# A change to a kernel

A Trainium2 kernel in raw Bass. Each change is traced through the code before it is run; then its result is given, and at the end why.

## The inputs

From the reference program:

~~~python
kernel_name = 'mk_lm_tower_d1_tok_ids256_r4_a0cb89'
~~~

The reference program's inputs, by name, type and shape:

~~~text
x: int32 [8, 512]
L0_tok_emb: float32 [64, 128]
L0_tok_W_upd: float32 [128, 128]
L0_tok_b_upd: float32 [128]
L0_tok_W_f: float32 [128, 128]
L0_tok_b_f: float32 [128]
L0_tok_decay_param: float32 [1]
L0_tok_norm_g: float32 [128]
L0_tok_norm_b: float32 [128]
L0_tok_cms_ln_g: float32 [4, 128]
L0_tok_cms_ln_b: float32 [4, 128]
L0_tok_cms_W1: float32 [4, 128, 512]
L0_tok_cms_b1: float32 [4, 512]
L0_tok_cms_W2: float32 [4, 512, 128]
L0_tok_cms_b2: float32 [4, 128]
L0_tok_head_W: float32 [128, 64]
L0_tok_head_b: float32 [64]
L0_attn_t: float32 [4]
L0_attn_w_qkv: float32 [64, 384]
L0_attn_mem_kv: float32 [2, 4, 32, 4]
L0_attn_w_out: float32 [128, 64]
L0_attn_b_out: float32 [64]
L0_attn_g_out: float32 [64]
L0_attn_g_pre: float32 [64]
L0_ffn_gamma: float32 [64]
L0_ffn_beta: float32 [64]
L0_ffn_Wr: float32 [64, 8]
L0_ffn_br: float32 [8]
L0_ffn_W1: float32 [8, 64, 128]
L0_ffn_b1: float32 [8, 128]
L0_ffn_W2: float32 [8, 128, 64]
L0_ffn_b2: float32 [8, 64]
~~~

## The kernel

This version passes the check below. Parts that the changes do not touch are left out, as marked.

~~~python
import concourse.bass as bass
from concourse import mybir
from contextlib import ExitStack
fp32 = mybir.dt.float32
fp32r = mybir.dt.float32r
i32 = mybir.dt.int32
u32 = mybir.dt.uint32
ALU = mybir.AluOpType
ACT = mybir.ActivationFunctionType
AX = mybir.AxisListType
P = 128
B, S, V = 8, 512, 64
NT = S // P
# ... lines 14 to 16 left out
HEADS, DH, NMEM = 4, 32, 4
E = 8
EPS = 1e-5
FREE = 1
SKEW = 4
LEAD = 6
GATES_AT = (4, 8, 20, 26, 32, 46, 54)
REPEATS = 3
FILLERS = (3, 3, 0, 1, 2, 1, 0, 2)
AHEAD = 5
SPREAD_BY_PE = 3
HALF = B // 2
HEAD_BANK = (7, 6)
HIDDEN_BANK = (4, 0)
EARLY_HEADS = 5
FIRST_LAP = -B - 1
W1_BANK = (0, 5, 4, 5)
POOL_ROWS = (3, 4, 5, 7)
W2_ORDER = (3, 0, 1, 2)
TOKC = B
C_BUPD, C_BF, C_NG, C_NB = 0, 1, 2, 3
C_LNG, C_LNB, C_B2 = 4, 8, 12
C_B1 = 16
C_GPRE, C_GAMMA, C_BETA = 32, 33, 34
C_EB1 = 35
C_MK = 43
NCOL = 47
R_HEADB, R_BOUT, R_GOUT, R_BR, R_DECAY = 0, 64, 128, 192, 200
NROW = 201
K_ID, K_CEN, K_BLK, K_II, K_BACK8, K_VOC, K_SEL, K_HALF = 0, 128, 256, 384, 448, 456, 457, 465
# ... lines 47 to 52 stand in the diff
def place_in(n):
    return n if n < 4 else 2 * n - 4
def place_ffn(j):
    return 2 * j + 5 if j < 3 else B + j
def q_bank(b):
    return 6 if b < 7 else 1
def product_bank(b):
    return 7 if b < 7 else 5
def ez_bank(b):
    return 6 if b < 4 else 1
def logits_bank(p):
    return 1 if p else 6
# ... lines 65 to 70 stand in the diff
def last_use(n, bank_of):
    return max((k for k in range(n) if bank_of(k) == bank_of(n) and not alone(k)), default=None)
def whole(n):
    return n in WHOLE
def alone(n):
    return n in ALONE
def alone_before(n):
    return sum(alone(k) for k in range(n))
def gated(n):
    return sum(not alone(k) for k in range(n))
def split(n):
    return not whole(n) and not alone(n)
def rounded(n):
# ... lines 84 to 89 stand in the diff
    return sum(lo_by_dve(k) for k in range(n))
class Own:
    def __init__(self, engine, semaphore):
        self.engine, self.semaphore, self.n = engine, semaphore, 0
    def inc(self, instruction):
        instruction.then_inc(self.semaphore, 1)
        self.n += 1
        return self.n
    def wait(self, value):
        self.engine.wait_ge(self.semaphore, value)
def build(nc, tok_in, emb_in, wupd_in, wf_in, w1_in, w2_in, headw_in, cols_in, rows_in, cons_in,
          wqkv_in, wout_in, memv_in, wr_in, ew1_in, ew2_in, eb2_in, out_hbm):
    ctx = ExitStack()
    with ctx:
        def sb(name, shape, dt=fp32):
            return ctx.enter_context(nc.sbuf_tensor(name, shape, dt))
        def sem(name):
            return ctx.enter_context(nc.semaphore(name))
        x = sb("x", [P, B, S])
        w_all = sb("w_all", [P, L, 2, F, 2, P])
        hid = sb("hid", [P, 2, F, S])
        hid_hi = sb("hid_hi", [P, 2, F, S], fp32r)
        hid_lo = sb("hid_lo", [P, 2, F, S], fp32r)
        xn = sb("xn", [P, 2, S])
        xn_hi = sb("xn_hi", [P, 2, S], fp32r)
        xn_lo = sb("xn_lo", [P, 2, S], fp32r)
        hh = sb("hh", [P, 2, B, NT * D2])
        cols = sb("cols", [P, NCOL])
        rows = sb("rows", [P, NROW])
        cons = sb("cons", [P, NCON])
# ... lines 120 to 130 left out
        scratch = sb("scratch", [P, 8, S])
        rstd_row = sb("rstd_row", [P, 4, S])
        w2_raw = rstd_row
# ... lines 134 to 159 left out
        ew2 = sb("ew2", [P, E, 2, D2], fp32r)
        wr_raw = sb("wr_raw", [P, E])
        wr_g = sb("wr_g", [P, E])
        wr = sb("wr", [P, 2, E], fp32r)
        w2_whole = sb("w2_whole", [P, len(WHOLE_EXPERTS), P])
        eb2_raw = sb("eb2_raw", [4 * E, D2])
        eb2_hi = sb("eb2_hi", [4 * E, D2], fp32r)
        eb2_lo = sb("eb2_lo", [4 * E, D2])
        eb2_mix = sb("eb2_mix", [4 * E, D2])
        eb2 = sb("eb2", [P, P], fp32r)
        sel = sb("sel", [P, E], fp32r)
        br_fold = sb("br_fold", [P, E])
        eb1_fold = sb("eb1_fold", [P, E])
        bout_share = sb("bout_share", [P, 2 * D2])
        gate_half = sb("gate_half", [P, len(ALONE) // 2, NT, 2])
        st0 = sb("st0", [P, B, NT, 6])
        mv0 = sb("mv0", [P, B, NT, 2])
        ew1_g = sb("ew1_g", [P, E * P])
        sr_in = sb("sr_in", [P, B, 2, NT])
        sr = sb("sr", [P, B, 2, NT])
        ezf = sb("ezf", [P, 2, NT * D2])
        qT = sb("qT", [P, 2, S])
        osq = sb("osq", [P, 2, NT * D2])
        osum = sb("osum", [P, 2, NT])
        e2o = sb("e2o", [P, 2, NT])
        r2 = sb("r2", [P, 2, NT])
        st1 = sb("st1", [P, 2, NT, 6])
        mv1 = sb("mv1", [P, 2, NT, 2])
        h1v = sb("h1v", [P, 2, 2, NT])
# ... lines 189 to 194 stand in the diff
        def two_rows(space, first, width):
            return space[:, first:first + 2 * width].rearrange("p (k n) -> p k n", k=2)
        xc = two_rows(scratch[:, 3, :], 0, NT * D2)
        zf = two_rows(scratch[:, 4, :], 0, NT * D2)
        zst = two_rows(weights_space, L * 2 * F * P, NT * 2 * D2)
        q_sb = x
        v_sb, kT = rstd_row[:, 0:2, :], rstd_row[:, 2:4, :]
        kexp = two_rows(scratch_space, 0, KEXP)
        ctm = two_rows(scratch_space, 2 * KEXP, P)
        memT = sb("memT", [P, 2, P])
        mx_sb = sb("mx_sb", [P, 4, P])
        zt = xn_hi
        qmax = sb("qmax", [P, 2, NT * HEADS])
        qsum = sb("qsum", [P, 2, NT * HEADS])
        qrec = sb("qrec", [P, 2, NT * HEADS])
        kstat = sb("kstat", [P, 2, 6])
        R = B * NT
        zst1 = two_rows(ew1_raw[:, :], 0, S)
        lg, eq1, oh1, eq2, oh2, wgt = (scratch[:, n // 2, n % 2 * R * E:(n % 2 + 1) * R * E]
                                       .rearrange("p (r e) -> p r e", e=E) for n in range(6))
        w_pad = w_all[:, 0:2, :, :, :, :].rearrange("p l w f h n -> p (l w f h) n")
        top = sb("top", [P, 8, R])
        def group(p):
            first, count = GROUPS[p]
            return slice(first * NT, (first + count) * NT)
        def group_size(p):
            return GROUPS[p][1] * NT
        z_all = hid_hi[:, :, :, :].rearrange("p a f s -> p (a f s)")
        wT_all = hid_lo[:, :, :, :].rearrange("p a f s -> p (a f s)")
        NHG, NSLOT = 8, 6
        hw_hi = weights_space[:, 5120:5120 + NSLOT * S].bitcast(fp32r)
        y_sb = scratch[:, 5:7, :]
        def hg(s):
            return hid[:, 0, s, :] if s < 4 else x[:, s - 2, :]
        def hw(s):
            return hid[:, 1, s, :] if s < 4 else x[:, s - 4, :]
        def hw_lo(s):
            if s < 4:
                return (xn_hi, xn_lo)[s // 2][:, s % 2, :]
            return weights_space[:, 4096 + (s - 4) * S:4096 + (s - 3) * S].bitcast(fp32r)
        ps = ctx.enter_context(nc.psum_tensor("ps", [P, 8, 512], fp32))
        bank = [ps[:, n, :] for n in range(8)]
        YB, TB, BB = 4, 6, 7
        def parts_of_row(b):
            return (slice(0, S),) if b < B - 1 else (slice(0, S // 2), slice(S // 2, S))
        def sum_bank(b, k):
            return bank[6 + b % 2] if b < B - 1 else bank[6 * k]
        ld = {n: sem("ld_" + n) for n in
              ("cons", "cols", "rows", "emb", "wupd", "wf", "w1", "w2", "headw", "wqkv", "wout",
# ... lines 244 to 259 left out
        wqkv_ready, late_weights = sem("wqkv_ready"), sem("late_weights")
        onehot_dve, onehot_pool = sem("onehot_dve"), sem("onehot_pool")
        decay_done, looked_up = sem("decay_done"), sem("looked_up")
        decay_copied, scanned, pre_ready = sem("decay_copied"), sem("scanned"), sem("pre_ready")
        x_t, stats_ready, rstd_ready = sem("x_transposed"), sem("stats_ready"), sem("rstd_ready")
        rstd_stored, rstd_loaded = sem("rstd_stored"), sem("rstd_loaded")
        rstd_bc, normed, x_ready = sem("rstd_broadcast"), sem("normed"), sem("x_ready")
        x0_ready, memory_looked_up = sem("x0_ready"), sem("memory_looked_up")
        xhi_ready, xlo_ready = sem("xhi_ready"), sem("xlo_ready")
        mm1_done, gelu_done = sem("mm1_done"), sem("gelu_done")
        hhi_ready, hlo_ready, mm2_done = sem("hhi_ready"), sem("hlo_ready"), sem("mm2_done")
        head_done, h0_ready, mv0_ready = sem("head_done"), sem("h0_ready"), sem("mv0_ready")
        sr_ready, xc_ready = sem("sr_ready"), sem("xc_ready")
        z_ready, zhi_ready, zlo_ready = sem("z_ready"), sem("zhi_ready"), sem("zlo_ready")
        res_ready = sem("residual_ready")
        z_t, zt_ready = sem("z_transposed"), sem("zt_ready")
        k_done, qv_done = sem("k_done"), sem("qv_done")
        kmax_ready, kexp_ready, v_ready = sem("kmax_ready"), sem("kexp_ready"), sem("v_ready")
        qsub_ready, qexp_ready, qn_ready = sem("qsub_ready"), sem("qexp_ready"), sem("qn_ready")
        k_t, kt_ready, q_t, qt_ready = sem("k_t"), sem("kt_ready"), sem("q_t"), sem("qt_ready")
        ctx_done, ctm_ready, m_done, m_ready = (sem("ctx_done"), sem("ctm_ready"), sem("m_done"),
                                                sem("m_ready"))
        o_done, osq_ready, osum_ready, r2_ready = (sem("o_done"), sem("osq_ready"), sem("osum_ready"),
                                                   sem("r2_ready"))
        h1_ready, mv1_ready, s1_ready = sem("h1_ready"), sem("mv1_ready"), sem("s1_ready")
        ez_ready, ezhi_ready, ezlo_ready = sem("ez_ready"), sem("ezhi_ready"), sem("ezlo_ready")
        ez_t, ezt_ready, eza_ready = sem("ez_t"), sem("ezt_ready"), sem("eza_ready")
        logits_taken = sem("logits_taken")
        router_done, gap_ready, gate_tanh = sem("router_done"), sem("gap_ready"), sem("gate_tanh")
        gates_ready, gates_t, gates_copied = sem("gates_ready"), sem("gates_t"), sem("gates_copied")
# ... lines 290 to 295 stand in the diff
        yt_done, out_ready = sem("yt_done"), sem("out_ready")
        stored = [sem("stored0"), sem("stored1")]
        def alone_out(n):
            half = (n - ALONE[0]) % 2 * (S // 2)
            return bank[1 if n >= E else 6][:, half:half + S // 2]
        def per_tile(ap, width):
            return ap.unsqueeze(2).broadcast_to([P, NT, width])
        def tiles(ap, width=D2):
            return ap.rearrange("p (t c) -> p t c", c=width)
        def row64(first):
            return rows[:, first:first + D2].unsqueeze(1).broadcast_to([P, NT, D2])
        def o_view(b):
            return bank[product_bank(b)].rearrange("p (w t c) -> p w t c", w=2, t=NT)
        qv_view = ps[:, 2:4, :].rearrange("p a n -> p (a n)").rearrange("p (t w c) -> p t w c", t=NT, w=2)
        block = ctx.enter_context(nc.Block())
        @block.sync
        def _(sp):
            def load(name, dst, src):
                sp.dma_start(dst, src).then_inc(ld[name], 16)
            def load_tokens(c):
                piece = slice(c * (B * S // TOKC), (c + 1) * (B * S // TOKC))
                sp.dma_start(toks[:, piece], tok_in[piece].partition_broadcast(P)).then_inc(ld_tok[c], 16)
            load("cons", cons[:, :], cons_in)
            load("emb", emb2, emb_in)
            load("wupd", wupd, wupd_in)
            load("cols", cols[:, :], cols_in)
            load("rows", rows[:, :], rows_in.partition_broadcast(P))
            load("wf", wf, wf_in)
            for c in range(3):
                load_tokens(c)
            load("w1", w1_raw.rearrange("p l n -> p (l n)"), w1_in)
            for c in range(3, 5):
                load_tokens(c)
            load("w2", w2_raw[:, :, :].rearrange("p l n -> p (l n)"), w2_in)
            for c in range(5, TOKC):
                load_tokens(c)
            load("headw", headw[:, :], headw_in)
            load("wqkv", wqkv_raw[:, :], wqkv_in)
            load("wout", wout[:, 0:D2], wout_in)
            load("memv", memv[:, :], memv_in)
            load("wr", wr_raw[:, :], wr_in)
            load("ew1", ew1_raw[:, :], ew1_in)
            load("ew2", ew2_raw[:, :, :].rearrange("p e n -> p (e n)"), ew2_in)
            load("eb2", eb2_raw[:, :], eb2_in)
            for j in range(SPREAD_BY_PE, L * B):
                slot = j % 4
                if j < SPREAD_BY_PE + L:
                    sp.wait_ge(w2_lo_ready, j - SPREAD_BY_PE + 1)
                sp.wait_ge(rstd_ready, B + j + 1)
                sp.dma_start(roots_hbm[slot].rearrange("(p t) -> p t", t=NT), rstd[:, slot, :]).then_inc(rstd_stored, 16)
# ... lines 346 to 357 stand in the diff
        def _(pool):
            own = Own(pool, own_pool)
            pool.memset(two[:, :], 2.0)
            pool.memset(eps_row[:, :], EPS)
            pool.memset(mhalf[:, :], -0.5).then_inc(mhalf_set, 1)
            def w2_lo(i):
                l = W2_ORDER[i]
                pool.wait_ge(w2_hi_ready, i + 1)
                pool.tensor_tensor(w_all[:, l, 1, :, 1, :].bitcast(fp32r),
                                   w2_raw[:, l, :].rearrange("p (f n) -> p f n", f=F),
                                   w_all[:, l, 1, :, 0, :], ALU.subtract).then_inc(w2_lo_ready, 1)
            def inverse_root_of_input(n):
                place = place_in(n)
                pool.wait_ge(stats_ready, place + 1 + FREE)
                v = own.inc(pool.tensor_scalar(var_x[:, n, :], squares_sum[:, n, :], 1.0 / D, EPS, ALU.mult, ALU.add))
                own.wait(v)
                pool.tensor_tensor(rstd[:, place % 4, :], var_x[:, n, :], mhalf[:, 0:NT],
                                   ALU.pow).then_inc(rstd_ready, 1)
            def inverse_root_of_row(n, slot):
                pool.wait_ge(stats_ready, n + 1 + FREE)
                st, vi = stats6[:, slot, :, :], var_in[:, slot, :, :]
                own.inc(pool.tensor_tensor(vi[:, 0, :], st[:, :, 1], st[:, :, 4], ALU.subtract))
                v = own.inc(pool.tensor_tensor(vi[:, 1, :], st[:, :, 2], st[:, :, 5], ALU.add))
                own.wait(v)
                v = own.inc(pool.tensor_scalar(vi[:, 1, :], vi[:, 1, :], 4.0 / D, 4.0 * EPS, ALU.mult, ALU.add))
                own.inc(pool.tensor_tensor(vi[:, 0, :], vi[:, 0, :], vi[:, 0, :], ALU.mult))
                own.wait(v + 1)
                v = own.inc(pool.tensor_tensor(vi[:, 2, :], vi[:, 0, :], vi[:, 1, :], ALU.add))
                own.wait(v)
                v = own.inc(pool.tensor_tensor(vi[:, 0, :], vi[:, 2, :], mhalf[:, 0:NT], ALU.pow))
                own.wait(v)
                pool.tensor_tensor(rstd[:, slot, :], vi[:, 0, :], two[:, 0:NT], ALU.mult).then_inc(rstd_ready, 1)
            def one_hot(n):
                pool.wait_ge(ld_tok[n], 16)
                pool.tensor_scalar(onehot[:, n * S:(n + 1) * S], toks[:, n * S:(n + 1) * S], vocab_id, None,
# ... lines 393 to 433 left out
            def residual_base(b):
# ... lines 435 to 437 left out
                v = own.inc(pool.tensor_tensor(tiles(xc[:, b % 2, :]), tiles(xc[:, b % 2, :]),
                                               per_tile(sr[:, b, 1, :], D2), ALU.mult))
                own.wait(v)
                pool.tensor_tensor(h0[:, b, :], h0[:, b, :], xc[:, b % 2, :], ALU.add).then_inc(res_ready, 1)
            def output_norm(b, k):
                pool.wait_ge(osum_ready, b + 1)
                v = own.inc(pool.tensor_scalar(e2o[:, k, :], osum[:, k, :], 1.0 / D2, 1e-24 / D2, ALU.mult, ALU.max))
                own.wait(v)
                pool.tensor_tensor(r2[:, k, :], e2o[:, k, :], mhalf[:, 0:NT], ALU.pow).then_inc(r2_ready, 1)
            def expert_norm(b, k):
                pool.wait_ge(mv1_ready, b + 1)
                mv, vi = mv1[:, k, :, :], h1v[:, k, :, :]
                v = own.inc(pool.tensor_scalar(vi[:, 0, :], mv[:, :, 1], 1.0 + EPS, EPS * EPS, ALU.mult, ALU.add))
                own.inc(pool.tensor_scalar(vi[:, 1, :], mv[:, :, 0], -1.0, None, ALU.mult))
# ... lines 452 to 454 left out
                pool.tensor_tensor(s1_shift[:, k, :], vi[:, 1, :], s1[:, k, :], ALU.mult).then_inc(s1_ready, 1)
            pool.wait_ge(ld["ew2"], 16)
            for k, e in enumerate(WHOLE_EXPERTS):
                pool.tensor_copy(w2_whole[:, k, 0:D2], ew2_raw[:, e, :]).then_inc(whole_ready, 1)
            pool.memset(w2_whole[:, :, D2:P], 0.0).then_inc(whole_ready, 1)
# ... lines 460 to 476 left out
            def hidden_lo(n):
                slot = n % NSLOT
                pool.wait_ge(hwhi_act, rounded(n + 1))
                pool.tensor_tensor(hw_lo(slot), hw(slot), hw_hi[:, slot * S:(slot + 1) * S].bitcast(fp32),
                                   ALU.subtract).then_inc(hwlo_pool, 1)
            for n in range(UNITS):
# ... lines 483 to 495 left out
        def _(act):
            act.preload_act_table(ACT.Gelu)
            act.wait_ge(ld["rows"], 16)
            act.activation(small[:, 0:1], rows[:, R_DECAY:R_DECAY + 1], ACT.Tanh, scale=0.5).then_inc(tanh_done, 1)
# ... lines 500 to 630 left out
            def exp_k(b, k):
                act.wait_ge(kmax_ready, b + 1)
                act.activation(kexp[:, k, 0:S], bank[4 * k + 1], ACT.Exp, bias=kstat[:, k, 1:2],
                               accum_out=kstat[:, k, 2:3])
                act.activation(kexp[:, k, S:S + NMEM], cols[:, C_MK:C_MK + NMEM], ACT.Exp,
# ... lines 636 to 668 left out
            def expert_z_turned(b):
                act.wait_ge(ez_t, b + 1)
                act.activation(z_all[:, b * S:(b + 1) * S], bank[ez_bank(b)], ACT.Copy).then_inc(eza_ready, 1)
# ... lines 672 to 675 left out
            def copy_gates(b):
                act.wait_ge(gates_t, b + 1)
                act.activation(wT_all[:, b * S:(b + 1) * S], bank[gates_bank(b)], ACT.Copy,
                               scale=0.5).then_inc(gates_copied, 1)
            def copy_sum(b):
                act.wait_ge(y_done, b + 1)
                for part in parts_of_row(b):
                    act.activation(y_sb[:, b % 2, part], bank[6 + b % 2][:, part], ACT.Copy).then_inc(y_copied, 1)
            def gelu(n):
                act.wait_ge(e1_done, n + 1)
                if n >= NHG and alone(n - NHG):
                    act.wait_ge(alone_done, alone_before(n - NHG + 1))
                elif n >= NHG:
                    act.wait_ge(hw_ready, gated(n - NHG + 1))
                act.activation(hg(n % NHG), bank[HIDDEN_BANK[n % 2]], ACT.Gelu,
                               bias=eb1_fold[:, n % E:n % E + 1]).then_inc(eg_done, 1)
            def hidden_hi(n):
                slot = n % NSLOT
                act.wait_ge(hw_ready, gated(n + 1))
                act.activation(hw_hi[:, slot * S:(slot + 1) * S], hw(slot), ACT.Copy).then_inc(hwhi_act, 1)
# ... lines 696 to 734 left out
            for n in range(UNITS + SKEW + 2):
                m, u = divmod(n, E)
                if u == SKEW + 1 and n >= E:
                    copy_sum(m - 1)
                if n + LEAD < UNITS:
                    gelu(n + LEAD)
                if 1 <= n <= UNITS and split(n - 1):
# ... lines 742 to 769 left out
                if n in GATES_AT:
                    copy_gates(GATES_AT.index(n) + 1)
        @block.vector
        def _(dve):
# ... lines 774 to 786 left out
            own.inc(dve.tensor_scalar(small[:, 1:2], small[:, 0:1], 0.5, 0.5, ALU.mult, ALU.add))
            own.inc(dve.tensor_scalar(small[:, 2:3], small[:, 0:1], -0.5, 0.5, ALU.mult, ALU.add))
            v = own.inc(dve.tensor_scalar(small[:, 3:4], vocab_id, 0.0, None, ALU.is_equal))
            own.wait(v)
            v = own.inc(dve.scalar_tensor_tensor(small[:, 4:5], small[:, 2:3], small[:, 3:4], small[:, 1:2],
                                                 ALU.mult, ALU.add))
# ... lines 793 to 800 left out
            v = own.inc(dve.tensor_scalar(small[:, 7:9], small[:, 5:7], -1.0 / D, None, ALU.mult))
# ... lines 802 to 809 left out
            def row_stats(slot, waited):
                dve.wait_ge(x_t, waited)
                for t in range(NT):
                    last = dve.bn_stats(stats6[:, slot, t, :], bank[TB][:, t * P:(t + 1) * P])
                last.then_inc(stats_ready, 1)
            def one_hot(n):
                dve.wait_ge(ld_tok[n], 16)
                dve.tensor_scalar(onehot[:, n * S:(n + 1) * S], toks[:, n * S:(n + 1) * S], vocab_id, None,
                                  ALU.is_equal).then_inc(onehot_dve, 1)
            def scan(n):
                dve.wait_ge(decay_copied, n + 1)
                dve.wait_ge(memory_looked_up, n + 1)
                dve.tensor_tensor_scan(x[:, n, :], scratch[:, 2 + n % 2, :], bank[2 + n % 2], 0.0,
                                       ALU.mult, ALU.add).then_inc(scanned, 1)
# ... lines 824 to 828 left out
            def norm(n):
                dve.wait_ge(rstd_bc, place_in(n) + 1)
                dve.tensor_tensor(x[:, n, :], x[:, n, :], bank[BB],
                                  ALU.mult).then_inc(normed, 1)
# ... lines 833 to 852 left out
            def norm_x(j):
                if j < SPREAD_BY_PE:
                    dve.wait_ge(rstd_bc, place_ffn(j) + 1)
                    dve.tensor_tensor(xn[:, j % 2, :], x[:, j % B, :], bank[BB], ALU.mult).then_inc(normed, 1)
                else:
                    dve.wait_ge(rstd_loaded, (j - SPREAD_BY_PE + 1) * 16)
                    dve.tensor_tensor(xn[:, j % 2, :], x[:, j % B, :], rstd_row[:, j % 4, :], ALU.mult).then_inc(normed, 1)
# ... lines 860 to 876 left out
            def output_weights():
                v = own.inc(dve.tensor_scalar(bout_share[:, 0:D2], rows[:, R_BOUT:R_BOUT + D2], 1.0 / HEADS, None, ALU.mult))
                dve.wait_ge(ld["wout"], 16)
                dve.tensor_tensor(wout[:, D2:P], wout[:, 0:D2], rows[:, R_GOUT:R_GOUT + D2], ALU.mult).then_inc(wout_gained, 1)
                own.wait(v)
                own.inc(dve.tensor_tensor(bout_share[:, D2:P], bout_share[:, 0:D2], rows[:, R_GOUT:R_GOUT + D2], ALU.mult))
# ... lines 883 to 903 left out
            def expert_bias_half(v):
                own.wait(v)
                return own.inc(dve.tensor_scalar(eb2_mix[:, :], eb2_mix[:, :], cons[0:4 * E, K_HALF:K_HALF + 1], None, ALU.mult))
# ... lines 907 to 920 left out
            def z_of(b, k):
# ... lines 922 to 925 left out
                dve.tensor_tensor(tiles(zf[:, k, :]), tiles(xc[:, k, :]), per_tile(sr[:, b, 0, :], D2),
                                  ALU.mult).then_inc(z_ready, 1)
# ... lines 928 to 939 left out
            dve.tensor_tensor(br_fold[:, :], bank[5][:, L * F + E:L * F + 2 * E], rows[:, R_BR:R_BR + E], ALU.add)
# ... lines 941 to 1000 left out
            def negated(k, v):
                own.wait(v)
                dve.tensor_scalar(kstat[:, k, 1:2], kstat[:, k, 0:1], mk_max[:, 0:1], -1.0, ALU.max,
                                  ALU.mult).then_inc(kmax_ready, 1)
# ... lines 1005 to 1016 left out
            def softmaxes(b, k):
                dve.wait_ge(qexp_ready, b + 1)
                v = own.inc(dve.reduce_sum(qsum[:, k, :], q_by_head(b), AX.X))
                v_k = own.inc(dve.tensor_scalar(kstat[:, k, 4:5], kstat[:, k, 2:3], kstat[:, k, 3:4], float(DH) ** 0.5,
                                                ALU.add, ALU.mult))
# ... lines 1022 to 1026 left out
                dve.tensor_tensor(q_by_head(b), q_by_head(b), qrec[:, k, :].unsqueeze(2)
                                  .broadcast_to([P, NT * HEADS, DH]), ALU.mult).then_inc(qn_ready, 1)
                return v_k
            def masked_context(b, k):
                dve.wait_ge(ctx_done, b + 1)
                dve.tensor_tensor(ctm[:, k, :], bank[4 * k + 1][:, P:2 * P], blkmask, ALU.mult).then_inc(ctm_ready, 1)
            def scaled_m(b, k, v):
                own.wait(v)
                dve.wait_ge(m_done, b + 1)
                dve.scalar_tensor_tensor(mx_sb[:, b % 4, :], bank[4 * k + 1][:, 2 * P:3 * P], kstat[:, k, 5:6],
                                         bout_share[:, :], ALU.mult, ALU.add).then_inc(m_ready, 1)
# ... lines 1038 to 1040 left out
            def scaled_output(b, k):
                dve.wait_ge(r2_ready, b + 1)
                dve.wait_ge(res_ready, b + 1)
                for t in range(NT):
                    tile = slice(t * D2, (t + 1) * D2)
                    last = dve.scalar_tensor_tensor(h1[:, b, :][:, tile], o_view(b)[:, 1, t, :], r2[:, k, t:t + 1],
                                                    h0[:, b, :][:, tile], ALU.mult, ALU.add)
                last.then_inc(h1_ready, 1)
            def residual_moments(b, k):
                dve.wait_ge(h1_ready, b + 1)
# ... lines 1051 to 1076 left out
            def first_hot(p, v):
# ... lines 1078 to 1080 left out
                chain(dve.tensor_tensor(e1, e1, later(p), ALU.mult))
# ... lines 1082 to 1084 left out
            def second_max(p, v):
# ... lines 1086 to 1088 left out
                chain(dve.scalar_tensor_tensor(l, o1, -3e38, l, ALU.mult, ALU.add))
                chain(dve.reduce_max(top[:, 2, r], l, AX.X))
                dve.tensor_tensor(top[:, 4, r], top[:, 0, r], top[:, 2, r], ALU.subtract).then_inc(gap_ready, 1)
                own.inc(dve.tensor_tensor(e2, l, each(top[:, 2, r], p), ALU.is_equal))
                return own.n
            def second_hot(p, v):
                r = group(p)
                e2, o2 = (a[:, r, :] for a in (eq2, oh2))
                own.wait(v)
                chain(dve.tensor_tensor(e2, e2, later(p), ALU.mult))
                chain(dve.reduce_max(top[:, 3, r], e2, AX.X))
                own.inc(dve.tensor_tensor(o2, e2, each(top[:, 3, r], p), ALU.is_equal))
                return own.n
            def weights(p, v):
                r = group(p)
                o1, o2, total, gap, w = (a[:, r, :] for a in (oh1, oh2, eq1, eq2, wgt))
                own.wait(v)
                own.inc(dve.tensor_tensor(total, o1, o2, ALU.add))
                chain(dve.tensor_tensor(gap, o1, o2, ALU.subtract))
                dve.wait_ge(gate_tanh, p + 1)
                chain(dve.tensor_tensor(w, gap, each(top[:, 5, r], p), ALU.mult))
                own.inc(dve.tensor_tensor(w, w, total, ALU.add))
                return own.n
            def gates_out(p, v):
                r = group(p)
                for k, n in enumerate(ALONE[0::2]):
                    b, e = divmod(n, E)
                    if GROUP_OF[b] == p:
                        own.wait(v)
                        own.inc(dve.tensor_scalar(gate_half[:, k, :, :], wgt[:, b * NT:(b + 1) * NT, e:e + 2], 0.5, None, ALU.mult))
                twice = wgt[:, r, :].unsqueeze(2).broadcast_to([P, group_size(p), 2, E])
                parts = w_pad[:, r, 0:4 * E].rearrange("p r (c n) -> p r c n", c=2)
                own.wait(v)
# ... lines 1122 to 1130 stand in the diff
            def hidden_lo(n):
                slot = n % NSLOT
                dve.wait_ge(hwhi_act, rounded(n + 1))
                dve.tensor_tensor(hw_lo(slot), hw(slot), hw_hi[:, slot * S:(slot + 1) * S].bitcast(fp32),
                                  ALU.subtract).then_inc(hwlo_dve, 1)
            def output(b):
                for k, part in enumerate(parts_of_row(b)):
                    t = slice(part.start // P, part.stop // P)
                    halves, row = tiles(sum_bank(b, k), P)[:, t, :], tiles(h1[:, b, :])[:, t, :]
                    dve.wait_ge(yt_done, b + k + 1)
                    v = own.inc(dve.tensor_tensor(row, halves[:, :, 0:D2], row, ALU.add))
                    own.wait(v)
                    dve.tensor_tensor(row, halves[:, :, D2:P], row, ALU.add).then_inc(out_ready, 1)
            def alone_sum(n):
                k = ALONE.index(n)
                dve.wait_ge(alone_done, k + 1)
                own.wait(own.n)
                for t in range(NT):
                    part = slice(t * D2, (t + 1) * D2)
                    v = own.inc(dve.scalar_tensor_tensor(h1[:, n // E, :][:, part], alone_out(n)[:, part],
                                                         gate_half[:, k // 2, t, k % 2:k % 2 + 1],
                                                         h1[:, n // E, :][:, part], ALU.mult, ALU.add))
                own.wait(v)
                dve.sem_inc(alone_taken, 1)
            v_total = [0] * B
            for m in range(FIRST_LAP, -1):
                a, c, e, f = m + 9, m + 8, m + 6, m + 5
                max_k(a, a % 2)
                negated(a % 2, own.n)
# ... lines 1160 to 1202 left out
            for n in range(UNITS + E + 1):
                m, u = divmod(n, E)
                if n < UNITS and not alone(n):
# ... lines 1206 to 1242 left out
                if u == 0 and n == UNITS + E:
                    alone_sum(UNITS - 2)
                    alone_sum(UNITS - 1)
                if u == 0 and n >= 2 * E:
                    output(m - 2)
                if 1 <= n <= UNITS and lo_by_dve(n - 1):
                    hidden_lo(n - 1)
        @block.tensor
        def _(pe):
            def mm(out, lhsT, rhs, start=True, stop=True):
                return pe.matmul(out, lhsT, rhs, start=start, stop=stop)
# ... lines 1254 to 1258 left out
            mm(bank[7][:, 0:P], wupd, embT).then_inc(u_done, 1)
# ... lines 1260 to 1262 left out
            mm(bank[4][:, 0:1], centre, cols[:, C_BF:C_BF + 1])
            mm(bank[5][:, 0:P], uT, wf).then_inc(tmem_done, 1)
# ... lines 1265 to 1272 left out
            def broadcast(slot, n):
                pe.wait_ge(rstd_ready, n + 1)
                pe.wait_ge(normed, n + FREE)
                for t in range(NT):
                    last = pe.transpose(bank[BB][:, t * P:(t + 1) * P], rstd[:, slot, t:t + 1].broadcast_to([P, P]), ident)
                last.then_inc(rstd_bc, 1)
            def look_up(n):
                row = onehot[:, n * S:(n + 1) * S]
                if n in POOL_ROWS:
                    pe.wait_ge(onehot_pool, POOL_ROWS.index(n) + 1)
                else:
                    pe.wait_ge(onehot_dve, sum(k not in POOL_ROWS for k in range(n + 1)))
                if n >= 2:
                    pe.wait_ge(decay_copied, n - 1)
                mm(bank[n % 2], tab[:, 0, :], row).then_inc(decay_done, 1)
                if n >= 2:
                    pe.wait_ge(scanned, n - 1 + FREE)
                mm(bank[2 + n % 2], tab[:, 1, :], row).then_inc(memory_looked_up, 1)
            def look_up_embedding(n):
                if n >= 1:
                    pe.wait_ge(pre_ready, n)
                mm(bank[4], tab[:, 2, :], onehot[:, n * S:(n + 1) * S]).then_inc(looked_up, 1)
            def keep_clock_at(n, to, times):
                for _ in range(times):
                    mm(to[:, 2 * L * F:S], tab[:, 2, :], onehot[:, n * S + 2 * L * F:(n + 1) * S])
            def bias_fold(l):
                for f in range(F):
                    last = mm(bank[5][:, l * F + f:l * F + f + 1], w1_raw[:, l, f * P:(f + 1) * P],
                              cols[:, C_LNB + l:C_LNB + l + 1])
            def centre_w1(l):
# ... lines 1303 to 1311 left out
                mm(bank[W1_BANK[l]], centre, scratch[:, 4 + l, :]).then_inc(w1_centred, 1)
            def expert_fold(experts, router=False):
                beta = cols[0:D2, C_BETA:C_BETA + 1]
                first = L * F
                for e in experts:
                    last = mm(bank[5][:, first + e:first + e + 1], ew1_raw[0:D2, e * P:(e + 1) * P], beta)
                if router:
                    last = mm(bank[5][:, first + E:first + 2 * E], beta.broadcast_to([D2, P]), wr_raw[0:D2, :])
                    last.then_inc(folds_done, 1)
            for _ in range(2):
                mm(bank[3][:, 0:448], ident, cons[:, 0:448])
# ... lines 1323 to 1357 left out
            def up(j, parts=range(F)):
                pe.wait_ge(xlo_ready, j + 1)
                for f in parts:
# ... lines 1361 to 1364 left out
                    mm(bank[f], hi, xn_hi[:, j % 2, :], stop=False)
                    mm(bank[f], hi, xn_lo[:, j % 2, :], start=False, stop=False)
                    mm(bank[f], lo, xn_hi[:, j % 2, :], start=False).then_inc(mm1_done, 1)
            def down(j):
                if j % B == 0:
                    pe.wait_ge(w2_lo_ready, W2_ORDER.index(j // B) + 1)
# ... lines 1371 to 1376 left out
                for f in range(F):
# ... lines 1378 to 1381 left out
                    mm(bank[YB + j % 2], hi, hid_hi[:, j % 2, f, :], start=f == 0, stop=False)
                    mm(bank[YB + j % 2], hi, hid_lo[:, j % 2, f, :], start=False, stop=False)
                    last = mm(bank[YB + j % 2], lo, hid_hi[:, j % 2, f, :], start=False, stop=f == F - 1)
                last.then_inc(mm2_done, 1)
            def head(b):
# ... lines 1387 to 1389 left out
                for t in range(NT):
                    last = mm(bank[HEAD_BANK[b % 2]][:, t * D2:(t + 1) * D2], x[:, b, t * P:(t + 1) * P], headw[:, :])
# ... lines 1392 to 1425 left out
            def row_of(buf, n):
                return buf[:, n // E * S:(n // E + 1) * S]
# ... lines 1428 to 1444 left out
            def keys(b, k):
# ... lines 1446 to 1449 left out
                mm(kb, wqkv[:, 0, P:2 * P], zt[:, k, :], stop=False)
                mm(kb, wqkv[:, 1, P:2 * P], zt[:, k, :], start=False).then_inc(k_done, 1)
            def queries_and_values(b, k):
# ... lines 1453 to 1455 left out
                for t in range(NT):
                    for h in range(2):
                        w = wqkv[:, h, :].rearrange("p (c n) -> p c n", c=3)[:, 0:3:2, :]
                        last = mm(qv_view[:, t, :, :], zt[:, k, t * P:(t + 1) * P], w, start=h == 0, stop=h == 1)
                last.then_inc(qv_done, 1)
            def k_transposes(b, k):
# ... lines 1462 to 1465 left out
                pe.transpose(bank[4 * k + 1][0:NMEM, 0:P], kexp[:, k, S:S + NMEM], ident).then_inc(k_t, 1)
            def context(b, k):
# ... lines 1468 to 1470 left out
                for t in range(NT):
                    mm(cb, v_sb[:, k, t * P:(t + 1) * P], kT[:, k, t * P:(t + 1) * P], start=t == 0, stop=False)
                mm(cb, memv[:, :], memT[0:NMEM, k, :], start=False).then_inc(ctx_done, 1)
# ... lines 1474 to 1481 left out
            def projected_context(b, k):
                pe.wait_ge(ctm_ready, b + 1)
                mm(bank[4 * k + 1][:, 2 * P:3 * P], ctm[:, k, :], wout[:, :]).then_inc(m_done, 1)
            def keep_clock_beside(times):
                pe.wait_ge(m_ready, B - 1)
                for _ in range(times):
                    mm(bank[1], ew1[:, 0, 0:P], row_of(z_all, 0))
            def keep_clock(c, times=REPEATS):
                spare = bank[4 - 4 * (c % 2)]
                for _ in range(times):
                    mm(spare, wqkv[:, 0, P:2 * P], zt[:, 1 - c % 2, :])
            def attend(b, k):
                pe.wait_ge(m_ready, b + 1)
                pe.wait_ge(qt_ready, b + 1)
                if 1 <= b < 7:
                    pe.wait_ge(h1_ready, b)
                for t in range(NT):
                    last = mm(o_view(b)[:, :, t, :], qT[:, k, t * P:(t + 1) * P],
# ... lines 1500 to 1506 left out
            def logits(p):
                wait_turned()
                to = bank[logits_bank(p)]
                for r in range(group_size(p)):
                    s0 = (GROUPS[p][0] * NT + r) * P
                    last = mm(to[:, r * 2 * E:(r + 1) * 2 * E], z_all[:, s0:s0 + P],
# ... lines 1513 to 1515 left out
            def turn_gates(b):
                pe.wait_ge(gates_ready, GROUP_OF[b] + 1)
# ... lines 1518 to 1525 left out
            def hidden(n):
# ... lines 1527 to 1529 left out
                mm(bank[HIDDEN_BANK[n % 2]], ew1[:, 0, e * P:(e + 1) * P], row_of(z_all, n), stop=False)
                mm(bank[HIDDEN_BANK[n % 2]], ew1[:, 1, e * P:(e + 1) * P], row_of(z_all, n), start=False).then_inc(e1_done, 1)
            def alone_product(n):
# ... lines 1533 to 1536 left out
                for t in range(NT):
                    last = mm(alone_out(n)[:, t * D2:(t + 1) * D2], hg(n % NHG)[:, t * P:(t + 1) * P], ew2_raw[:, n % E, :])
# ... lines 1539 to 1565 left out
                if f >= 0:
                    expert_z_transposes(f, f % 2)
                if a == B - 1:
                    keep_clock(c, 2)
                if d >= 0:
                    attend(d, d % 2)
                if a == 1:
                    head(7)
                if a + 1 < B:
                    keys(a + 1, (a + 1) % 2)
                if a == 0:
                    head(5)
                    k_transposes(0, 0)
                if a + 1 < B:
                    queries_and_values(a + 1, (a + 1) % 2)
            logits(0)
            pe.wait_ge(late_weights, 4)
            hidden(0)
            k_transposes(7, 1)
            q_transposes(6, 0)
            pe.wait_ge(kt_ready, B)
            hidden(1)
            hidden(2)
            context(7, 1)
            hidden(3)
            keep_clock_beside(3)
            pe.wait_ge(qsub_ready, B)
            turn_gates(0)
            expert_z_transposes(4, 0)
            hidden(4)
# ... lines 1596 to 1605 stand in the diff
                b = n // E
                if b >= 2:
                    pe.wait_ge(out_ready, b - 1 + FREE)
                mm(bank[6 + b % 2], eb2[:, :], row_of(wT_all, n), stop=False)
            def second_products(n):
                b, e, slot = n // E, n % E, n % NSLOT
                if whole(n):
                    pe.wait_ge(whole_ready, len(WHOLE_EXPERTS) + 1)
                    pe.wait_ge(hw_ready, gated(n + 1))
                    mm(bank[6 + b % 2], w2_whole[:, WHOLE_EXPERTS.index(e), :], hw(slot), start=False, stop=False)
                    return
                w = ew2[:, e, :, :].rearrange("p h n -> p (h n)")
                if lo_by_dve(n):
                    pe.wait_ge(hwlo_dve, units_by_dve(n + 1))
                else:
                    pe.wait_ge(hwlo_pool, rounded(n + 1) - units_by_dve(n + 1))
                mm(bank[6 + b % 2], w, hw_hi[:, slot * S:(slot + 1) * S], start=False, stop=False)
                last = mm(bank[6 + b % 2], w, hw_lo(slot), start=False, stop=ends_row(n))
                if ends_row(n):
                    last.then_inc(y_done, 1)
            def turn_sum(b):
                if b == B - 1:
                    pe.wait_ge(out_ready, b + FREE)
                for k, part in enumerate(parts_of_row(b)):
                    pe.wait_ge(y_copied, b + k + 1)
                    for t in range(part.start // P, part.stop // P):
                        last = pe.transpose(sum_bank(b, k)[:, t * P:(t + 1) * P], y_sb[:, b % 2, t * P:(t + 1) * P], ident)
                    last.then_inc(yt_done, 1)
            for n in range(UNITS + SKEW + 4):
                m, u = divmod(n, E)
                if n < UNITS:
                    if u == 0:
# ... lines 1638 to 1644 stand in the diff
                if u == SKEW and m < B:
                    bias_sum(m * E)
                if n == 0:
                    projected_context(7, 1)
                if n == 2:
                    q_transposes(7, 1)
                if n == 5:
                    attend(6, 0)
                if n == E + 1:
                    attend(7, 1)
                if n in GATES_AT:
                    turn_gates(GATES_AT.index(n) + 1)
                if SKEW <= n < UNITS + SKEW and not alone(n - SKEW):
                    second_products(n - SKEW)
                if n in (UNITS - 3, UNITS - 2):
                    alone_product(n + 1)
                if u == SKEW + 3 and n >= E:
                    turn_sum(m - 1)
                if n == E + 5:
                    expert_z_transposes(5, 1)
                if n == 2 * E + 1:
                    logits(1)
                if n == 3 * E - 1:
                    expert_z_transposes(6, 0)
                if n == 4 * E - 3:
                    expert_z_transposes(7, 1)
                if n == 4 * E + 3:
                    logits(2)
def kernel(**inputs):
# ... lines 1674 to 1688 left out
    rows = np.concatenate([tok["head_b"], att["b_out"], att["g_out"], ffn["br"], tok["decay_param"]])
# ... lines 1690 to 1699 left out
    arrays = {
        "tokens": a["x"].reshape(B * S),
# ... lines 1702 to 1708 left out
        "rows": rows,
# ... lines 1710 to 1720 left out
    args = [nc.dram_tensor("in_" + n, t.shape, mybir.dt.from_np(t.dtype), kind="ExternalInput").ap()
            for n, t in arrays.items()]
    out = nc.dram_tensor("out", (B, S, D2), fp32, kind="ExternalOutput").ap()
# ... lines 1724 to 1726 left out
~~~

## The check

Each version is built for the chip and then run in the instruction-level simulator with its race detector on. The run must end, and the outputs must be finite and agree with the reference within bounds. A version can fail by a data race, a semaphore race, a deadlock, NaN or inf, wrong values, a read of memory that it has not written, or a refusal by the build. The simulator fills memory that was never written with NaN and refuses most reads of bytes that still belong to an earlier tile.

## Change 1, to the kernel above

~~~diff
--- before.py
+++ after.py
@@ -47,6 +47,7 @@
 NCON = 466
 LO_BY_DVE = (0, 2, 4, 6)
 UNITS = B * E
+BY_DMA = 2 * E
 WHOLE = (E + 3, 2 * E + 3)
 WHOLE_EXPERTS = (3,)
 ALONE = (UNITS - 2, UNITS - 1)
@@ -65,6 +66,7 @@
 def gates_bank(b):
     return 1 if b else 2
 GROUPS = ((0, 4), (4, 2), (6, 2))
+GROUPS_ROWS = ((0, 1, 2, 3), (4, 5), (6, 7))
 GROUP_OF = (0, 0, 0, 0, 1, 1, 2, 2)
 def spread_bank(n):
     return (2, 3)[n % 2] if n < 2 * E else (2, 3, 5)[(n - 2 * E + 2) % 3]
@@ -84,6 +86,10 @@
     return sum(split(k) for k in range(n))
 def lo_by_dve(n):
     return split(n) and (n % E in LO_BY_DVE or n == UNITS - 3)
+def spread_by_dma(n):
+    return n >= BY_DMA and not alone(n)
+def loaded(n):
+    return sum(spread_by_dma(k) for k in range(n))
 def ends_row(n):
     return all(alone(k) for k in range(n + 1, (n // E + 1) * E))
 def units_by_dve(n):
@@ -189,6 +195,9 @@
         s1 = sb("s1", [P, 2, NT])
         s1_shift = sb("s1_shift", [P, 2, NT])
         KEXP = S + NMEM
+        gates_hbm = nc.dram_tensor("gates_rows", (B, E, S), fp32).ap()
+        gates_tok = sb("gates_tok", [P, B, E, NT])
+        gate_spread = rstd_row
         roots_hbm = nc.dram_tensor("roots", (4, P * NT), fp32).ap()
         weights_space = w_all[:, :, :, :, :, :].rearrange("p l w f h n -> p (l w f h n)")
         scratch_space = scratch[:, 5:8, :].rearrange("p a s -> p (a s)")
@@ -290,6 +299,7 @@
         pad_zeroed = sem("pad_zeroed")
         e1_done, wb_done, eg_done = sem("e1_done"), sem("wb_done"), sem("eg_done")
         hw_ready, hwhi_act = sem("hw_ready"), sem("hwhi_act")
+        gates_split, gates_stored, gates_loaded = sem("gates_split"), sem("gates_stored"), sem("gates_loaded")
         alone_done, alone_taken = sem("alone_done"), sem("alone_taken")
         hwlo_dve, hwlo_pool = sem("hwlo_dve"), sem("hwlo_pool")
         e2_done, y_done, y_copied = sem("e2_done"), sem("y_done"), sem("y_copied")
@@ -346,12 +356,38 @@
                 sp.wait_ge(rstd_stored, (j - SPREAD_BY_PE + 1) * 16)
                 sp.wait_ge(normed, B + j - 3 + FREE)
                 sp.dma_start(rstd_row[:, slot, :], roots_hbm[slot].partition_broadcast(P)).then_inc(rstd_loaded, 16)
-            for b in range(B):
+            def store_gates(p):
+                sp.wait_ge(gates_split, p + 1)
+                for b in GROUPS_ROWS[p]:
+                    sp.dma_start(gates_hbm[b].rearrange("e (p t) -> p e t", t=NT),
+                                 gates_tok[:, b, :, :]).then_inc(gates_stored, 16)
+            def load_gates(n):
+                b, e = divmod(n, E)
+                if n == BY_DMA:
+                    sp.wait_ge(ctx_done, B)
+                if n >= BY_DMA + 4:
+                    sp.wait_ge(hw_ready, gated(n - 3))
+                sp.wait_ge(gates_stored, 16 * (b + 1 if b < 4 else 6 if b < 6 else 8))
+                sp.dma_start(gate_spread[:, n % 4, :], gates_hbm[b, e].partition_broadcast(P)).then_inc(gates_loaded, 16)
+            def store_output(b):
                 dst = out_hbm[b, :, :].rearrange("(t p) c -> p t c", p=P)
                 for k, part in enumerate(parts_of_row(b)):
                     t = slice(part.start // P, part.stop // P)
                     sp.wait_ge(out_ready, b + k + 1 + FREE)
                     sp.dma_start(dst[:, t, :], tiles(h1[:, b, :])[:, t, :]).then_inc(stored[(b + k) % 2], 16)
+            store_gates(0)
+            for n in range(BY_DMA, UNITS):
+                m, u = divmod(n, E)
+                if u == 5:
+                    store_output(m - 2)
+                if n == 3 * E + 4:
+                    store_gates(1)
+                if n == 6 * E - 1:
+                    store_gates(2)
+                if spread_by_dma(n):
+                    load_gates(n)
+            store_output(B - 2)
+            store_output(B - 1)
             sp.wait_ge(stored[0], 16 * (B // 2 + 1))
             sp.wait_ge(stored[1], 16 * (B // 2))
         @block.gpsimd
@@ -1122,9 +1158,20 @@
                 chain(dve.tensor_copy(parts[:, :, :, 0:E].bitcast(fp32r), twice))
                 dve.tensor_tensor(parts[:, :, :, E:2 * E].bitcast(fp32r), twice, parts[:, :, :, 0:E],
                                   ALU.subtract).then_inc(gates_ready, 1)
+                rows = GROUPS_ROWS[p]
+                dve.tensor_scalar(gates_tok[:, rows[0]:rows[-1] + 1, :, :],
+                                  wgt[:, r, :].rearrange("p (b t) e -> p b e t", t=NT),
+                                  0.5, None, ALU.mult).then_inc(gates_split, 1)
             def dve_job(n):
                 slot = n % NSLOT
                 dve.wait_ge(eg_done, n + 1)
+                if spread_by_dma(n):
+                    dve.wait_ge(gates_loaded, 16 * loaded(n + 1))
+                    dve.tensor_tensor(hw(slot).rearrange("p (t q) -> p t q", t=NT),
+                                      hg(n % NHG).rearrange("p (t q) -> p t q", t=NT),
+                                      gate_spread[:, n % 4, :].rearrange("p (q t) -> p t q", t=NT),
+                                      ALU.mult).then_inc(hw_ready, 1)
+                    return
                 dve.wait_ge(wb_done, gated(n + 1))
                 dve.tensor_tensor(hw(slot), hg(n % NHG), bank[spread_bank(n)],
                                   ALU.mult).then_inc(hw_ready, 1)
@@ -1596,10 +1643,8 @@
             hidden(5)
             def spread_gates(n):
                 e = n % E
-                if n == 2 * E:
-                    pe.wait_ge(h1_ready, B)
                 last = last_use(n, spread_bank)
-                if last is not None and n != 2 * E:
+                if last is not None:
                     pe.wait_ge(hw_ready, gated(last + 1))
                 mm(bank[spread_bank(n)], sel[:, e:e + 1].broadcast_to([P, P]), row_of(wT_all, n)).then_inc(wb_done, 1)
             def bias_sum(n):
@@ -1638,7 +1683,9 @@
                         pe.wait_ge(gates_copied, m + 1)
                     if n == E + SKEW:
                         pe.wait_ge(h1_ready, 7)
-                    if not alone(n):
+                    if n == 2 * E:
+                        pe.wait_ge(h1_ready, B)
+                    if n < BY_DMA:
                         spread_gates(n)
                 if n + LEAD < UNITS:
                     hidden(n + LEAD)
~~~

### Trace

1. Hunks in order.
- Constants: `BY_DMA = 16`, `GROUPS_ROWS`, `spread_by_dma`, `loaded`.
- Memory: `gates_hbm` (8,8,512), `gates_tok` [P,8,8,4] (1 KiB per partition), and `gate_spread`, another name for `rstd_row`.
- Semaphores: `gates_split`, `gates_stored`, `gates_loaded`.
- SP: gate stores and loads are interleaved with the output stores.
- DVE: `gates_out` also writes `gates_tok`. `dve_job(n)` for 16..61 reads `gate_spread` instead of a PSUM bank, and its `wb_done` wait is gone.
- PE: `spread_gates` runs only for n < 16, and the wait on `h1_ready` B moves into the loop.

2. Layout. Tile t, partition p is token t*128+p. The store puts it at p*4+t (`"e (p t) -> p e t"`). The load broadcasts the row, and `"p (q t) -> p t q"` reads q*4+t for hidden column t*128+q. This matches, and the scale 0.5 equals `copy_gates`' scale on `twice`. The indices are right.

3. Operand rules. The new `tensor_scalar` has a partition dim and three free dims in SBUF fp32, the rank `parts` already has. The job reads `hg` and `gate_spread` from partition 0, both in SBUF. `wgt` is finished before `own.wait(v)` in `gates_out`. Legal. The SBUF growth is 1 KiB and the total cannot be formed from the printed lines.

4. Are `v_sb` and `kT` dead when load 16 overwrites `rstd_row`? `sp.wait_ge(ctx_done, B)` covers context(7), and PE matmuls complete in order, so all earlier contexts are covered too. Slot reuse: load 20 waits for `hw_ready` gated(17)=17, which is job 16, the reader of slot 0. Load 61 waits gated(58), which is job 57. The slots hold.

5. Deadlock on SP. At n=21 `store_output(0)` needs `output(0)`, done by DVE at iteration 16 after `turn_sum(0)` at PE step 15; load 16 is long issued. `store_gates(1)` at n=28 needs group 1, which PE already needs at step 26 for `turn_gates(4)`. `store_gates(2)` at 47 stands against PE step 46. The last in-loop output store is row 5 at n=61, then rows 6 and 7. The final counts 5 and 4 are unchanged. No cycle in the printed lines.

6. Semaphore counts of the DMAs. Rows 0..3 are stored back to back, and load 16 waits for 48 while 64 can arrive. Loads 16..19 share `gates_loaded`, and job 16 waits for 16. The Trainium skill's DMA page says two DMAs in flight on one semaphore can fill each other's count, and completion is not FIFO per issuing engine. On silicon, row 2 could be read stale. The old `rstd_loaded` stream has a similar shape, with up to four slots guarded by `normed`, but between two of its loads SP issues a roots store and waits for its full `rstd_stored` count. This is a possible fault whose detection is uncertain.

7. Waits removed with `wb_done`. Formerly job n waited for the spread issued at PE step n. That also proved `second_products(n-6)`, issued at step n-2, had finished. It protected slot n%6 of `hw`, `hw_hi` and `hw_lo`. Each needs another closing line now.

8. `hw`, read by PE only for the whole units 11 and 19. Job 17 rewrites slot 5 of unit 11 (product at step 15). DVE iteration 16 runs `output(0)`, waiting on `turn_sum(0)`, issued in step 15 after that product. Job 25 rewrites slot 1 of unit 19 (step 23). Iteration 24 runs `output(1)`, waiting on `turn_sum(1)` in step 23, after `second_products(19)`. Both are closed by `dve.wait_ge(yt_done, b + k + 1)`.

9. `hw_hi`, written by ACT `hidden_hi(k)` at ACT step k+1. In that step `gelu(k+7)` comes first and waits for `e1_done` k+8, which is `hidden(k+7)` at PE step k+1. The reader `second_products(k-6)` is at PE step k-2, earlier. Example k=30: gelu(37) needs PE step 31, and the product of unit 24 was issued at step 28. The middle of the loop is ordered.

10. The tail. `if n + LEAD < UNITS` ends gelu at ACT step 57 with gelu(63), waiting on `e1_done` 64, from `hidden(63)` in PE step 57. Within step 57 `hidden(63)` stands before `second_products(53)`. Units 57 and 58 rewrite slots of 51 and 52, read at steps 55 and 56: ordered. Unit 59 rewrites slot 5, read by `second_products(53)` at step 57 after `hidden(63)`: not covered. Unit 60 rewrites slot 0, read by unit 54's product at step 58: not covered. Unit 61 comes after `copy_sum(6)` at ACT step 61, whose `y_done` 7 covers unit 55.

11. Does another chain reach `hidden_hi(59)`? It waits for `hw_ready` gated(60)=60, which is job 59. Job 59 waits for `eg_done` 60 (gelu 59, from PE step 53) and `gates_loaded` 16*44=704. Load 59 waits for `hw_ready` gated(56)=56. The last DVE output is `output(5)` at iteration 56, proving `turn_sum(5)` at PE step 55. `hidden_lo(56)` and `hidden_lo(58)` wait only on `hwhi_act`, which reaches back to `hidden(63)`. ACT's `copy_gates(7)` at 54 and `copy_sum(5)` at 53 are earlier still. Before the change, `wb_done` gated(60) forced PE step 59. Nothing printed now orders ACT's write of `hw_hi` slot 5 after PE's read for unit 53. Some DVE and ACT loop lines are left out.

12. `hw_lo` of units 59 and 60 inherits the same gap, since the lo writers wait only on `hwhi_act`. PSUM banks 2, 3 and 5 simply lose users. The wait on `h1_ready` B is kept at n=16.

13. Weighing. The strongest finding is the lost ordering between `hidden_hi(59)`/`hidden_hi(60)` and `second_products(53)`/`(54)`, visible to a detector that follows semaphore order. The shared DMA counts of step 6 come second; they would be met earlier if the detector treats same-queue DMAs as unordered, as a semaphore or data race. The values would probably be right on a typical schedule. The forecast is a data race.

Verdict before the run: it fails with a data race (chance of passing: 30 in 100).

### Result

The version failed with a semaphore race.

~~~text
SemaphoreRace: SP (I-232) waits for semaphore $226 gates_stored >= 48, which can be met by SP (I-226) (incremented it to 16), SP (I-227) (incremented it to 32), SP (I-228) (incremented it to 48) and also by SP (I-227) (incremented it to 32), SP (I-228) (incremented it to 48), SP (I-229) (incremented it to 64): on hardware the wait may pass after either.
~~~

## Trying a fix

Step 6 found it: I-227 to I-229 can supply the 48 that I-232 awaits without I-226, row 0's store. `gates_loaded` repeats the slip. Whole-group counts and per-slot semaphores cure both. Steps 7 and 11 also require ordering after `second_products(n - 6)`, so `dve_job` must wait for it.

~~~diff
--- before.py
+++ after.py
@@ -90,5 +90,7 @@
     return n >= BY_DMA and not alone(n)
 def loaded(n):
-    return sum(spread_by_dma(k) for k in range(n))
+    return (n - BY_DMA) // 4 + 1
+def inside_row(n):
+    return sum(not ends_row(k) for k in range(n))
 def ends_row(n):
     return all(alone(k) for k in range(n + 1, (n // E + 1) * E))
@@ -300,5 +302,7 @@
         e1_done, wb_done, eg_done = sem("e1_done"), sem("wb_done"), sem("eg_done")
         hw_ready, hwhi_act = sem("hw_ready"), sem("hwhi_act")
-        gates_split, gates_stored, gates_loaded = sem("gates_split"), sem("gates_stored"), sem("gates_loaded")
+        gates_split, gates_stored = sem("gates_split"), sem("gates_stored")
+        gates_loaded = [sem("gates_loaded%d" % k) for k in range(4)]
+        product_done = sem("product_done")
         alone_done, alone_taken = sem("alone_done"), sem("alone_taken")
         hwlo_dve, hwlo_pool = sem("hwlo_dve"), sem("hwlo_pool")
@@ -368,6 +372,6 @@
                 if n >= BY_DMA + 4:
                     sp.wait_ge(hw_ready, gated(n - 3))
-                sp.wait_ge(gates_stored, 16 * (b + 1 if b < 4 else 6 if b < 6 else 8))
-                sp.dma_start(gate_spread[:, n % 4, :], gates_hbm[b, e].partition_broadcast(P)).then_inc(gates_loaded, 16)
+                sp.wait_ge(gates_stored, 16 * (4 if b < 4 else 6 if b < 6 else 8))
+                sp.dma_start(gate_spread[:, n % 4, :], gates_hbm[b, e].partition_broadcast(P)).then_inc(gates_loaded[n % 4], 16)
             def store_output(b):
                 dst = out_hbm[b, :, :].rearrange("(t p) c -> p t c", p=P)
@@ -1167,5 +1171,9 @@
                 dve.wait_ge(eg_done, n + 1)
                 if spread_by_dma(n):
-                    dve.wait_ge(gates_loaded, 16 * loaded(n + 1))
+                    if ends_row(n - NSLOT):
+                        dve.wait_ge(y_done, (n - NSLOT) // E + 1)
+                    else:
+                        dve.wait_ge(product_done, inside_row(n - NSLOT + 1))
+                    dve.wait_ge(gates_loaded[n % 4], 16 * loaded(n))
                     dve.tensor_tensor(hw(slot).rearrange("p (t q) -> p t q", t=NT),
                                       hg(n % NHG).rearrange("p (t q) -> p t q", t=NT),
@@ -1658,5 +1666,6 @@
                     pe.wait_ge(whole_ready, len(WHOLE_EXPERTS) + 1)
                     pe.wait_ge(hw_ready, gated(n + 1))
-                    mm(bank[6 + b % 2], w2_whole[:, WHOLE_EXPERTS.index(e), :], hw(slot), start=False, stop=False)
+                    mm(bank[6 + b % 2], w2_whole[:, WHOLE_EXPERTS.index(e), :], hw(slot),
+                       start=False, stop=False).then_inc(product_done, 1)
                     return
                 w = ew2[:, e, :, :].rearrange("p h n -> p (h n)")
@@ -1669,4 +1678,6 @@
                 if ends_row(n):
                     last.then_inc(y_done, 1)
+                else:
+                    last.then_inc(product_done, 1)
             def turn_sum(b):
                 if b == B - 1:
~~~

Every store wait now counts a whole group, and later groups are issued after such a wait. Each load semaphore has one load in flight, since its next load follows the job that waited. The product wait orders all reuse of `hw`, `hw_hi` and `hw_lo`, and is weaker than the former `wb_done` wait, so a cycle is unlikely. Four more semaphores, and PSUM orderings in left-out lines that leaned on the removed spreads, remain risks. A pass is more likely than not. Chance of passing: 75 in 100.

The patched version passed the check.

The run confirms that the three repairs together pass; the patched version was not run on a chip. It tested none alone, so the need for the per-slot `gates_loaded` semaphores and for `product_done` rests on the code. The patch cures the fault and keeps the DMA spread. Against change 1 it adds order: load 16 waits for row 3's store, and each job from 16 on waits for unit n - 6's product.

## Why change 1 failed

The Trainium skill's DMA page gives the rule: DMAs in flight on one semaphore can fill one another's count, and completion is not FIFO per issuing engine. Where nothing orders the transfers against one another or after the wait, a threshold below their total proves no particular one. Before the change these jobs had no such DMA: the spread was a PE product counted by `wb_done`. A chip could be harmed, since load 16 may read row 2 before it lands.

The trace in hindsight. Step 6 had the fault. Step 13 ranked it below the tail of the loop, although load 16 comes far earlier and the ambiguity holds on every schedule. Step 6 called its detection "uncertain", against the semaphore race listed in the check.

Step 10 is wrong on unit 60. `copy_sum(6)` stands before `hidden_hi(60)` in ACT step 61 and covers unit 54's product, so steps 12 and 13 overstate where they name unit 60 or 54. Step 11 speaks only of unit 59 and stands. Unit 59 remains a likely race, not run alone.

Step 8 called `hw` "read by PE only for the whole units" and tested no other reader. Pool's `hidden_lo` reads `hw(slot)` too. Job 23 rewrites the slot of unit 17 with no printed wait covering that read, whereas `wb_done` at PE step 23 formerly covered it through `second_products(17)`.

The patched version has neither gap: job n waits on `product_done` or `y_done` for unit n - 6.

To carry over. When several DMAs issued without waits share one semaphore, compare each wait with the total that may be in flight; a threshold below that total identifies no particular transfer. An increment that is not counted does no harm when it is ordered after the wait or after the increments that the wait counts, as when load 28 waits for 64 while rows 4 and 5 are being stored. When a wait is removed, list every engine that reads the rewritten buffer.
